# A change to a kernel

A Trainium2 kernel in raw Bass for eight cores. Each change is traced through the code before it is run; then its result is given, and at the end why.

## The inputs

From the reference program:

~~~python
kernel_name = 'mk_hybrid_d1_jaxref_1024_9a2c65'
~~~

The reference program's inputs, by name, type and shape, before any split over the cores:

~~~text
L0_attn_a_x: float32 [16, 2048, 1024]
L0_attn_a_w_q: float32 [1024, 1024]
L0_attn_a_w_k: float32 [1024, 1024]
L0_attn_a_w_v: float32 [1024, 1024]
L0_attn_a_w_o: float32 [1024, 1024]
L0_attn_b_Wqkv: float32 [1024, 3072]
L0_attn_b_bqkv: float32 [3072]
L0_attn_b_Wproj: float32 [1024, 1024]
L0_attn_b_bproj: float32 [1024]
L0_attn_b_gamma: float32 []
L0_ffn_G1_R: float32 [1, 32, 4, 32]
L0_ffn_G2_R: float32 [4, 16, 1, 16]
L0_ffn_G1_I: float32 [1, 32, 4, 32]
L0_ffn_G2_I: float32 [4, 16, 1, 16]
L0_ffn_bias_real: float32 [512]
L0_ffn_bias_imag: float32 [512]
~~~

## The kernel

This version passes the check below. Parts that the changes do not touch are left out, as marked.

~~~python
import contextlib
from math import factorial
import numpy as np
import concourse.bass as bass
import concourse.mybir as mybir
from concourse.bass_utils import run_bass_kernel_spmd
F32 = mybir.dt.float32
BF16 = mybir.dt.bfloat16
AF = mybir.ActivationFunctionType
ALU = mybir.AluOpType
AP = bass.AP
NCORE = 8
SEQ = 2
S = 2048
E = 1024
NT = 16
NPRE = 6
EPS = 1e-5
TWOPI_HI = np.float32(2 * np.pi)
D_HI = np.float32(np.float64(2 * np.pi) - np.float64(TWOPI_HI))
# ... lines 21 to 29 stand in the diff
ARENA = 210944
O_XT = 0
O_YQ = 32768
O_R3 = 65536
O_QK = O_R3
O_V = O_R3 + 32768
O_P = O_R3 + 57344
# ... lines 37 to 44 left out
O_W = O_R4
# ... lines 46 to 49 left out
O_TAB = 167936
O_XR = 184320
O_XH = 196608
O_TMP = 200704
O_R = 208896
XSLOT1 = [O_XR, O_XR + 4096, O_XR + 8192] + [O_QK + 16384 + i * 4096 for i in range(4)]
XSLOT = [O_XR, O_XR + 4096, O_XR + 8192, O_R3 + 65536]
XSLOTB = [O_XR, O_XR + 4096, O_XR + 8192, O_R3 + 57344, O_R3 + 61440]
class Tally:
    def __init__(self):
        self.n = {}
    def up(self, name, by=1):
        self.n[name] = self.n.get(name, 0) + by
# ... lines 63 to 70 stand in the diff
        "os0", "os1", "os2", "os3", "os4", "dec", "dece", "ur", "tm", "te", "sb", "mk", "mk1", "eb", "avm", "dr", "x3",
        "fPE", "fDVE", "fACT")
def build_nc():
    nc = bass.Bass("TRN2", target_bir_lowering=False)
    def din(name, shape, dt=F32):
        return nc.dram_tensor(name, shape, dt, kind="ExternalInput").ap()
    x_in = din("x", [SEQ, S, E])
    wqkv_a = din("wqkv_a", [4, 128, 6144])
# ... lines 79 to 81 left out
    wv_b = din("wv_b", [128, 8192])
    wp_b = din("wp_b", [128, 8192])
    bcol_in = din("bcol", [128, 24])
    bproj = din("bproj", [1, E])
    gam = din("gam", [1, 1])
    aexp = din("aexp", [2, 4, 512, 512])
    bexp = din("bexp", [2, 4, 512, 512])
    bffn = din("bffn", [1, E])
    out_t = nc.dram_tensor("out", [SEQ, S, E], F32, kind="ExternalOutput").ap()
    xscr = nc.dram_tensor("xscr", [SEQ, S, E], F32, kind="Internal").ap()
# ... lines 92 to 97 stand in the diff
            return es.enter_context(nc.sbuf_tensor(name, shape, dt))
        sem = {k: es.enter_context(nc.semaphore("s_" + k)) for k in SEMS}
        ar = sb("arena", [128, ARENA // 2], BF16)
        cpool = sb("cpool", [128, 8])
        identb = sb("identb", [128, 128], BF16)
        bcol = sb("bcol_s", [128, 24])
        bcolb = sb("bcolb", [128, 24], BF16)
        onesb = sb("onesb", [128, 1], BF16)
        qbias = sb("qbias", [128, 8])
        ucol = sb("ucol", [128, 8], BF16)
        c0col = sb("c0col", [128, 1])
        lngc = sb("lngc", [128, 1])
# ... lines 110 to 123 stand in the diff
            return ar[p0:p1, off // 2:off // 2 + n]
        def fv(off, n, p0=0, p1=128):
            return ar[p0:p1, off // 2:off // 2 + 2 * n].bitcast(F32)
        def bank(b, n=512, at=0):
            return ps[:, b * 512 + at:b * 512 + at + n]
        def bankb(b):
            return psb[:, b * 1024:(b + 1) * 1024]
        def xt(c, tok, n):
            return bv(O_XT + (c * 2048 + tok) * 2, n)
        def yq(s, c, at=0, n=512):
            return bv(O_YQ + (s * 4096 + c * 512 + at) * 2, n)
        def mat(off, c, at, n):
# ... lines 136 to 142 stand in the diff
        bvrep = bv(O_R, 1024)
        browf, browb = fv(O_TMP, 1024), fv(O_TMP + 4096, 1024)
        yraw, ysum = fv(O_XH, 512), fv(O_XH + 2048, 512)
        def stag(par, ab):
            return bv(O_STG + (par * 2 + ab) * 1024, 512)
        def sp_program(sy):
# ... lines 149 to 154 left out
            def shuffle(j):
                r = n.up("ro")
                par = (r - 1) % 2
                g, which, s = j // 8, (1 if j % 8 < 4 else 0), j % 4
# ... lines 159 to 190 stand in the diff
                for par in range(2):
                    sy.wait_ge(sem[f"sh{par}"], 128 * 16 * (q + 1))
                sy.wait_ge(sem["vf"], 32 * (q + 1))
                if q == 0:
                    sy.wait_ge(sem["ms"], 12 * 16)
                    sy.wait_ge(sem["bbs"], 16)
                sy.dma_start(out=bv(O_M, 6144), in_=mscr[:, :, :]).then_inc(sem["wm"], 16)
                sy.dma_start(out=browf, in_=AP(bffn.tensor, 0, [[0, 128], [1, 1024]])).then_inc(sem["brow"], 16)
# ... lines 199 to 206 left out
                sy.dma_start(out=fv(XSLOT[3], 1024), in_=x_in[q, 384:512, :]).then_inc(sem["xl3"], 16)
                if q == 0:
                    sy.wait_ge(sem["pcv"], 32)
# ... lines 210 to 233 left out
        def pool_program(g_):
# ... lines 235 to 239 left out
                    g_.wait_ge(sem[k], stage[0])
            def load_group(g):
                g_.dma_start(out=bv(O_W + (g % 2) * 12288, 6144), in_=wqkv_a[g]).then_inc(sem[f"wg{g % 2}"], 16)
# ... lines 243 to 307 stand in the diff
                                     channel_multiplier=-1).then_inc(sem["dec"], 1)
                if q == 0:
                    g_.wait_ge(sem["qm"], NPRE)
                    g_.wait_ge(sem["nma"], 16)
                    g_.wait_ge(sem["bb"], 1)
                    g_.wait_ge(sem["bbs"], 16)
# ... lines 314 to 319 stand in the diff
                                par = j % 2
                                a_, b_ = fv(O_XR + par * 4096, 512), fv(O_XR + par * 4096 + 2048, 512)
                                for jj in ((0, 1) if j == 0 else (j + 1,)):
                                    if jj < 32:
                                        kk, vv, cc = jj // 8, jj // 4 % 2, jj % 4
                                        o = O_XR + (jj % 2) * 4096
                                        g_.dma_start(out=fv(o, 512), in_=aexp[vv, cc, kk * 128:(kk + 1) * 128, :]).then_inc(sem[f"mld{jj % 2}"], 16)
# ... lines 327 to 330 left out
                                    g_.tensor_tensor(out=acc, in0=a_, in1=b_, op=ALU.mult).then_inc(sem["mm"], 1)
                                    g_.wait_ge(sem["mm"], n.up("mm"))
                                else:
                                    g_.tensor_tensor(out=prod, in0=a_, in1=b_, op=ALU.mult).then_inc(sem["mm"], 1)
                                    g_.wait_ge(sem["mm"], n.up("mm"))
                                    g_.tensor_tensor(out=acc, in0=acc, in1=prod, op=ALU.add).then_inc(sem["mm"], 1)
                                    g_.wait_ge(sem["mm"], n.up("mm"))
                        o1, o2, o3 = bv(O_R, 512), bv(O_R + 1024, 512), bv(O_R4 + 30720, 512)
                        if kc:
                            g_.wait_ge(sem["ms"], 48 * kc)
                        g_.tensor_copy(out=o1, in_=real).then_inc(sem["mo"], 1)
                        g_.tensor_tensor(out=prod, in0=real, in1=imag, op=ALU.add).then_inc(sem["mm"], 1)
                        g_.tensor_tensor(out=o3, in0=imag, in1=real, op=ALU.subtract).then_inc(sem["mo"], 1)
                        g_.wait_ge(sem["mm"], n.up("mm"))
                        g_.tensor_scalar(out=o2, in0=prod, scalar1=-1.0, scalar2=None, op0=ALU.mult).then_inc(sem["mo"], 1)
# ... lines 346 to 353 stand in the diff
                g_.wait_ge(sem["vf"], 32 * q + 32)
                load_mat(O_WO, wo_in, "wo")
                if q == 0:
                    load_mat(O_XT, wq_b, "pw1")
                    load_mat(O_XT + 16384, wk_b, "pw1")
                fence()
# ... lines 360 to 374 stand in the diff
                fence()
        def pe_program(t):
            n = Tally()
# ... lines 378 to 383 left out
            def mm(out, lhsT, rhs, c, last=7):
                return t.matmul(out, lhsT, rhs, start=(c == 0), stop=(c == last), skip_group_check=True)
# ... lines 386 to 403 left out
            def half_rope(g, j, ab, b, c):
                which, s = (1 if j < 4 else 0), j % 4
                return mm(bank(b), bv(O_W + (g % 2) * 12288 + ((which * 2 + ab) * 1024 + c * 128) * 2, 128),
                          xt(c, s * 512, 512), c)
            def weight_product(l_, r_, u, b):
                j, h = divmod(u, 2)
                for c in range(8):
                    i = mm(bank(b), mat(l_, c, j * 128, 128), mat(r_, c, h * 512, 512), c)
# ... lines 412 to 418 stand in the diff
                        t.wait_ge(sem["tea"], 48 * q + i - 1)
                    transposes(4 + i % 2, i % 2).then_inc(sem["tpa"], 1)
                    if i % 2 and i >= 3:
                        u = i // 2 - 1
                        t.wait_ge(sem["tea"], 48 * q + i - 1)
                        if u >= 2:
                            t.wait_ge(sem["va"], 8 * q + u - 1)
                        values_a(0, 2 * u, u % 2, 0)
                        values_a(0, 2 * u + 1, u % 2, 1).then_inc(sem["vf"], 1)
                t.wait_ge(sem["tea"], 48 * q + 16)
                t.wait_ge(sem["va"], 8 * q + 6)
# ... lines 430 to 447 stand in the diff
                        t.wait_ge(sem["rpm"], k - 2)
                    for ab in range(2):
# ... lines 450 to 455 stand in the diff
                    t.wait_ge(sem["pcv"], 16)
                def scores(it, kt):
                    g, pp, s = it // 8, it % 8 // 4, it % 4
                    k = q * 512 + it * 16 + kt
                    if kt == 0:
                        for par in range(2):
                            cnt = 4 * (4 * q + g) + 2 + ((s + 2 - par) // 2 if pp == 0 else 2)
# ... lines 463 to 465 left out
                    base = O_QK + ((g % 2) * 2 + pp) * 8192
# ... lines 467 to 478 left out
                def values(it, kt, way, second):
# ... lines 480 to 489 left out
                                t.wait_ge(sem["va"], 8 * (q + 1))
                                if g:
                                    t.wait_ge(sem["vd"], 24 * q + 8 * g)
                    off = O_V + (g % 2) * 12288 + kt * 768 + pp * 384
# ... lines 494 to 519 left out
                                i.then_inc(sem["qm"], 1)
# ... lines 521 to 557 left out
                    t.wait_ge(sem["pw1"], 128)
                    for u in range(16):
                        if u >= 4:
                            t.wait_ge(sem["pcv"], 16 + u - 3)
                        weight_product(O_XT, O_XT + 16384, u, u % 4).then_inc(sem["pcm"], 1)
# ... lines 563 to 568 left out
                    t.wait_ge(sem["rep"], 2)
# ... lines 570 to 572 left out
                    t.wait_ge(sem["pcv"], 32)
# ... lines 574 to 577 left out
                        t.wait_ge(sem["nmb"], 16 * q + i - 2)
                        if 16 * q + i - 3:
                            t.wait_ge(sem["teb"], 16 * q + i - 3)
                        transposes(5, 1).then_inc(sem["tpb"], 1)
# ... lines 582 to 590 left out
                        t.wait_ge(sem["nma"], 48 * q + 16 + i)
                        t.wait_ge(sem["tea"], 48 * q + 16 + i - 1)
                        if i >= 2:
                            t.wait_ge(sem["xf"], 32 * q + i - 1)
                        transposes(4, 0).then_inc(sem["tpa"], 1)
# ... lines 596 to 598 left out
                        t.wait_ge(sem["teb"], 16 * q + i - 2)
# ... lines 600 to 624 left out
                        t.wait_ge(sem["tea"], 48 * q + 16 + i)
# ... lines 626 to 631 left out
                        t.wait_ge(sem["nma"], 48 * q + 32 + i)
                        t.wait_ge(sem["tea"], 48 * q + 32 + i - 1)
                        transposes(4, (i - 1) % 2).then_inc(sem["tpa"], 1)
                    if i >= 2:
                        t.wait_ge(sem["tea"], 48 * q + 32 + i - 1)
# ... lines 637 to 658 left out
                        m.then_inc(sem["sb"], 1)
# ... lines 660 to 679 left out
        def dve_program(v):
            n = Tally()
            stage = [0]
            def fence():
                stage[0] += 1
# ... lines 685 to 707 stand in the diff
            def add_products(x_, b, b1):
                v.wait_ge(sem["fh"], n.up("fh"))
                v.tensor_tensor(out=x_, in0=ps[:, b * 512:(b + 2) * 512], in1=x_, op=ALU.add).then_inc(sem["xh"], 1)
                v.wait_ge(sem["fm"], n.up("fm"))
                v.wait_ge(sem["xh"], n.up("xh"))
                v.tensor_tensor(out=x_.rearrange("p (h c) -> p h c", h=2), in0=AP(ps, b1 * 512, [[4096, 128], [0, 2], [1, 512]]),
                                in1=x_.rearrange("p (h c) -> p h c", h=2), op=ALU.add).then_inc(sem["xf"], 1)
            def link(inst):
                inst.then_inc(sem["tv"], 1)
# ... lines 717 to 763 stand in the diff
                par, s = r % 2, j % 4
                cos_ = fv(O_TAB + s * 2048, 512)
                sin_ = fv(O_TAB + 8192 + s * 2048, 512)
                v.wait_ge(sem["qm"], r + 1)
                if r:
                    v.wait_ge(sem["ro"], r)
                v.tensor_tensor(out=tq_[0], in0=bank(pa), in1=cos_, op=ALU.mult)
                v.tensor_tensor(out=tq_[1], in0=bank(pb), in1=sin_, op=ALU.mult)
                v.tensor_tensor(out=tq_[2], in0=bank(pa), in1=sin_, op=ALU.mult)
                v.tensor_tensor(out=tq_[3], in0=bank(pb), in1=cos_, op=ALU.mult).then_inc(sem["rpm"], 1)
                v.wait_ge(sem["rpm"], r + 1)
                if r >= 2:
                    v.wait_ge(sem[f"sh{par}"], 128 * (r // 2))
# ... lines 777 to 797 stand in the diff
                        v.wait_ge(sem["yt"], q * 32 + it)
                    v.tensor_copy(out=yraw[0:64, :], in_=bank(4)[0:64, :])
# ... lines 800 to 802 left out
                def scale(it):
# ... lines 804 to 808 left out
                for it in range(32):
# ... lines 810 to 814 left out
                    if it < 24:
                        g, j = it // 8 + 1, it % 8
                        v.wait_ge(sem["vf"], 32 * q + 8 + it + 1)
                        off = O_V // 2 + (g % 2) * 6144 + 2 * j * 384
# ... lines 819 to 824 left out
                    v.tensor_copy(out=bkrep, in_=AP(bcolb, 8, [[24, 128], [1, 8], [0, 128]])).then_inc(sem["rep"], 1)
# ... lines 826 to 829 left out
                for i in range(NT + 1):
                    if i < NT:
                        x_ = fv(XSLOT[i % 4], 1024)
# ... lines 833 to 837 left out
                    if i >= 1:
                        v.wait_ge(sem["tea"], 48 * q + 16 + i)
                        at = O_XT // 2 + (i - 1) * 128
# ... lines 841 to 845 left out
                    if i >= 1:
                        x_ = fv(XSLOT[(i - 1) % 4], 1024)
# ... lines 848 to 852 left out
                            v.wait_ge(sem["tpb"], 16 * q + i - 1)
# ... lines 854 to 860 left out
                    v.wait_ge(sem["tea"], 48 * q + 32 + i + 1)
                    o = O_XT4 + (i % 2) * 2048
                    sum_parts(bv(O_XS + (i % 2) * 1024, 512), bv(o, 512), bv(o + 1024, 512))
                def add_ffn(i):
                    x_ = fv(XSLOTB[i % 5], 1024)
                    v.wait_ge(sem["pa"], 32 * q + 16 + i + 1)
                    add_products(x_, 6, (q * 68 + min((i + 3) // 4, 3) * 17) % 2)
                for s in range(4):
                    for d in range(4):
                        kt = 4 * s + d
                        u = q * 68 + s * 17 + 1 + kt
                        blk = bank(u % 2, 128, d * 128)
# ... lines 873 to 875 left out
                        v.wait_ge(sem["sb"], q * 64 + s * 16 + kt + 1)
# ... lines 877 to 883 left out
                    for qt in range(4):
                        i = 4 * s + qt
                        x_ = fv(XSLOTB[i % 5], 1024)
# ... lines 887 to 897 left out
                            v.wait_ge(sem["tpa"], 48 * q + 32 + i - 1)
# ... lines 899 to 907 left out
        def act_program(c):
            n = Tally()
            stage = [0]
            def fence():
                stage[0] += 1
# ... lines 913 to 925 stand in the diff
                c.activation(out=AP(ar, O_XT // 2 + tile * 128, [[ARENA // 2, 128], [2048, 8], [1, 128]]), in_=bankb(b),
                             func=AF.Copy).then_inc(sem["te" + a], 1)
            c.wait_ge(sem["init"], 2)
            for q in range(SEQ):
                def values_out(u):
                    c.wait_ge(sem["vf"], 32 * q + u + 1)
                    c.activation(out=AP(ar, O_V // 2 + 2 * u * 384, [[ARENA // 2, 128], [192, 4], [128, 2], [1, 64]]),
# ... lines 933 to 953 stand in the diff
                    c.wait_ge(sem["lg"], n.up("lg"))
                    c.wait_ge(sem["dec"], 1)
                    c.activation(out=dmat[:, :], in_=dmat[:, :], func=AF.Exp, scale=lngc[:, 0:1]).then_inc(sem["dece"], 1)
                    for u in range(16):
                        j, h = divmod(u, 2)
                        c.wait_ge(sem["pcm"], u + 1)
                        c.activation(out=bv(O_QK + 16384 + j * 2048 + h * 1024, 512), in_=bank(2 + u % 2),
                                     func=AF.Copy).then_inc(sem["pcv"], 1)
                for k in range(q * 512, (q + 1) * 512):
# ... lines 963 to 966 left out
                    c.activation(out=bv(O_P + (k % 6) * 2048, 1024), in_=ps[:, b * 512:(b + 2) * 512], func=AF.Exp,
                                 scale=0.125).then_inc(sem["ex"], 1)
                fence()
                if q == 0:
                    for u in range(16):
                        c.wait_ge(sem["pcm"], 16 + u + 1)
                        c.activation(out=mat(O_MQK, u // 2, (u % 2) * 512, 512), in_=bank(u % 4), func=AF.Copy).then_inc(sem["pcv"], 1)
# ... lines 974 to 985 stand in the diff
                        if (i - 3) % 4 == 3:
                            if i == 6 and q == 0:
                                c.wait_ge(sem["colv"], 1)
                            for oc in range(8):
                                c.wait_ge(sem["qpm"], n.up("qpm"))
# ... lines 991 to 996 stand in the diff
                for s in range(4):
                    u = q * 68 + s * 17
                    c.wait_ge(sem["tm"], q * 4 + s + 1)
                    c.activation(out=fv(O_TQ, 512), in_=bank(u % 2), func=AF.Identity, bias=c0col[:, 0:1]).then_inc(sem["te"], 1)
                    for kt in range(16):
                        k = q * 64 + s * 16 + kt
                        c.wait_ge(sem["sb"], k + 1)
                        if 4 * s <= kt < 4 * s + 4:
# ... lines 1005 to 1012 stand in the diff
                        i = 4 * s + qt
# ... lines 1014 to 1022 stand in the diff
        block.sync(sp_program)
        block.gpsimd(pool_program)
# ... lines 1025 to 1033 left out
def kernel(L0_attn_a_x, L0_attn_a_w_q, L0_attn_a_w_k, L0_attn_a_w_v, L0_attn_a_w_o,
# ... lines 1035 to 1041 left out
    def expand(G1, G2):
        t1 = np.transpose(G1[0], (1, 2, 0))
        Ae = np.broadcast_to(t1[:, :, None, :, None],
                             (4, 32, 16, 32, 16)).reshape(4, 512, 512)
        t2 = np.transpose(G2[:, :, 0, :], (0, 2, 1))
# ... lines 1047 to 1057 left out
    wqkv_a = np.stack([np.concatenate(split(wq, g) + split(wk, g) + [tiles(np.transpose(wv[g * 256:(g + 1) * 256]))], axis=1)
# ... lines 1059 to 1065 left out
        "wv_b": tiles(np.transpose(wb[:, 2048:3072])),
        "wp_b": tiles(np.asarray(L0_attn_b_Wproj, f32)),
# ... lines 1068 to 1083 left out
~~~

## The check

Each version is built for the chip and then run in the instruction-level simulator with its race detector on. The run must end, and the outputs must be finite and agree with the reference within bounds. A version can fail by a data race, a semaphore race, a deadlock, NaN or inf, wrong values, a read of memory that it has not written, or a refusal by the build. The simulator fills memory that was never written with NaN and refuses most reads of bytes that still belong to an earlier tile. The race detector takes semaphore waits and drains, with what follows from them, as order. Queue order serves between TensorE's matmuls and transposes, except in the row-tile case below; on another engine it does not order a compute instruction's write after an earlier compute instruction's read, whatever the distance. It also counts as data races, when nothing orders them, two engines on one PSUM bank and 32-partition quadrant, reads included; two matmuls from different row tiles of one tiling mode into one bank and quadrant; and two Pool instructions in which different Q7 cores both read or both write the same 16 partitions, the cores being counted from each operand's start partition. A wait on an engine's compute instruction covers its earlier compute instructions. Most reads of SBUF or PSUM bytes last written under another tensor's name are refused, padding included.

## Change 1, to the kernel above

~~~diff
--- before.py
+++ after.py
@@ -21,9 +21,10 @@
 D_LO = np.float32(np.float64(2 * np.pi) - np.float64(TWOPI_HI) - np.float64(D_HI))
 PI_HI = np.float32(np.pi)
 INV2PI = np.float32(1.0 / np.float64(TWOPI_HI))
-R32_64 = np.float64(10000.0) ** (np.float64(1) / 32)
-R32_HI = np.float32(R32_64)
-R32_LO = np.float32(R32_64 - np.float64(R32_HI))
+TP_A = float(np.float32(np.floor(np.float64(TWOPI_HI) * 512) / 512))
+TP_B = float(np.float32(np.float64(TWOPI_HI) - np.float64(TP_A)))
+TO_INT = 12582912.0
+FREQ = [float(np.float32(np.float64(10000.0) ** (np.float64(i) / 32))) for i in range(32)]
 CS = [float(np.float32((-1) ** k / factorial(2 * k + 1))) for k in range(11)]
 CC = [float(np.float32((-1) ** k / factorial(2 * k))) for k in range(12)]
 CVALS = [0.125, 0.03125, -0.5, -1.0]
@@ -63,8 +64,8 @@
         return self.n[name]
     def at(self, name):
         return self.n.get(name, 0)
-SEMS = ("init", "bias", "xl0", "xl1", "xl2", "xl3", "xl4", "xl5", "xl6", "bn", "ag", "nmr", "sta", "stb", "lg", "rsa", "rsb", "nma", "nmb",
-        "tpa", "tpb", "tea", "teb", "tabi", "tv", "pv", "freq", "tabg", "tabl", "wg0", "wg1", "pw0", "pw1", "pcm", "pcv",
+SEMS = ("init", "bias", "xl0", "xl1", "xl2", "xl3", "xl4", "xl5", "xl6", "bn", "sta", "stb", "lg", "veps", "rsl", "rsa", "rsb", "nma", "nmb",
+        "tpa", "tpb", "tea", "teb", "tabi", "tv", "tabg", "tabs", "tabl", "wv0", "wg0", "wg1", "pwp", "pwv", "pw1", "pcm", "pcv",
         "wvps", "mqs", "bb", "bbv", "bbs", "colm", "colv", "rep", "bprow", "vf", "va", "vd", "qm", "rpm", "ro",
         "sh0", "sh1", "sm", "ex", "av", "rc", "hv", "hf", "yn", "yt", "mld0", "mld1", "mm", "mo", "ms", "vones", "wo", "wm", "wq", "wvp",
         "brow", "om", "xo", "fh", "fm", "xh", "xsu", "xf", "pa", "pb", "vm", "ve", "qpm", "qe", "ss0", "ss1", "ss2", "ss3",
@@ -92,6 +93,7 @@
     mscr = nc.dram_tensor("mscr", [128, 4, 1536], BF16, kind="Internal").ap()
     mqkscr = nc.dram_tensor("mqkscr", [128, 8, 1024], BF16, kind="Internal").ap()
     wvpscr = nc.dram_tensor("wvpscr", [128, 8, 1024], BF16, kind="Internal").ap()
+    tabscr = nc.dram_tensor("tabscr", [2, 128, 512], F32, kind="Internal").ap()
     bbscr = nc.dram_tensor("bbscr", [1, E], F32, kind="Internal").ap()
     with contextlib.ExitStack() as es:
         def sb(name, shape, dt=F32):
@@ -110,14 +112,12 @@
         fcol = sb("fcol", [128, 1])
         bnst = sb("bnst", [128, 4 * 12])
         mv = sb("mv", [128, 8])
-        nmean = sb("nmean", [128, 2])
-        nmr = sb("nmr", [128, 2])
-        rstd = sb("rstd", [128, 8])
+        nmr = sb("nmr", [128, 4])
+        rstd = sb("rstd", [128, 4])
         recb = sb("recb", [128, 2])
         dmat = sb("dmat", [128, 128])
         ps = es.enter_context(nc.psum_tensor("ps", [128, 4096], F32))
         psb = ps[:, :].bitcast(BF16)
-        epsc = cpool[:, 7:8]
         for i, c_ in enumerate(CVALS):
             nc.const_aps.register(F32, float(np.float32(c_)), cpool[:, i:i + 1])
         def bv(off, n, p0=0, p1=128):
@@ -136,7 +136,6 @@
             return bv(off + (c * 1024 + at) * 2, n)
         tq_ = [fv(O_TMP + i * 2048, 512) for i in range(4)]
         cosg, sing = fv(O_STG, 512), fv(O_STG + 2048, 512)
-        tw = fv(O_P + 8192, 512, 0, 1)
         twt = fv(O_P + 8192, 512)
         bprow = fv(O_R4 + 28672, 1024, 0, 1)
         bkrep = bv(O_XH + 2048, 1024)
@@ -159,32 +158,33 @@
                 sy.wait_ge(sem["ro"], r)
                 for hh in range(4):
                     base = O_QK + (((g % 2) * 2 + hh // 2) * 2 + which) * 4096 + s * 1024
-                    for ab in range(2):
+                    for ab in range(1 if j < NPRE else 2):
                         p0 = (hh % 2) * 64 + ab * 32
                         sy.dma_start(out=bv(base, 512, p0, p0 + 32),
                                      in_=stag(par, ab)[32 * hh:32 * hh + 32, :]).then_inc(sem[f"sh{par}"], 16)
-            sy.dma_start(out=bcol[:, :], in_=bcol_in[:, :]).then_inc(sem["bias"], 16)
-            sy.dma_start(out=lngc[:, :], in_=AP(gam.tensor, 0, [[0, 128], [1, 1]])).then_inc(sem["bias"], 16)
-            sy.dma_start(out=bprow[:, :], in_=bproj[0:1, :]).then_inc(sem["bprow"], 16)
             for q in range(SEQ):
                 for i in range(NT):
                     if i >= 7:
                         sy.wait_ge(sem["nma"], 48 * q + i - 6)
                     sy.dma_start(out=fv(XSLOT1[i % 7], 1024), in_=x_in[q, i * 128:(i + 1) * 128, :]).then_inc(sem[f"xl{i % 7}"], 16)
                 if q == 0:
-                    sy.wait_ge(sem["tabg"], 1)
-                    for blk in range(4):
-                        for rep in range(4):
-                            for src, off in ((cosg, 0), (sing, 8192)):
-                                sy.dma_start(out=fv(O_TAB + off + blk * 2048, 512, rep * 32, rep * 32 + 32),
-                                             in_=src[blk * 32:blk * 32 + 32, :]).then_inc(sem["tabl"], 16)
+                    sy.dma_start(out=bcol[:, :], in_=bcol_in[:, :]).then_inc(sem["bias"], 16)
+                    sy.dma_start(out=lngc[:, :], in_=AP(gam.tensor, 0, [[0, 128], [1, 1]])).then_inc(sem["bias"], 16)
+                    sy.dma_start(out=bprow[:, :], in_=bproj[0:1, :]).then_inc(sem["bprow"], 16)
+                    for k, tab in ((1, sing), (0, cosg)):
+                        sy.wait_ge(sem["tabg"], 2 - k)
+                        sy.dma_start(out=tabscr[k], in_=tab).then_inc(sem["tabs"], 16)
+                        sy.wait_ge(sem["tabs"], 16 * (2 - k))
+                        for r in range(4):
+                            sy.dma_start(out=fv(O_TAB + k * 8192, 2048, r * 32, r * 32 + 32),
+                                         in_=AP(tabscr.tensor, k * 65536, [[512, 32], [16384, 4], [1, 512]])).then_inc(sem["tabl"], 16)
+                for j in range(NPRE):
+                    shuffle(j)
+                if q == 0:
+                    sy.wait_ge(sem["bbv"], 1)
+                    sy.dma_start(out=bbscr[0:1, :], in_=bprow[:, :]).then_inc(sem["bbs"], 16)
                     sy.wait_ge(sem["pcv"], 16)
                     sy.dma_start(out=wvpscr[:, :, :], in_=bv(O_QK + 16384, 8192)).then_inc(sem["wvps"], 16)
-                    sy.wait_ge(sem["bbv"], 1)
-                    sy.dma_start(out=bbscr[0:1, :], in_=bprow[:, :]).then_inc(sem["bbs"], 16)
-                for j in range(NPRE):
-                    shuffle(j)
-                if q == 0:
                     sy.wait_ge(sem["wvps"], 16)
                 for j in range(NPRE, 32):
                     shuffle(j)
@@ -243,65 +243,57 @@
             def load_mat(off, src, name):
                 for h in range(4):
                     g_.dma_start(out=bv(off + h * 4096, 2048), in_=src[:, h * 2048:(h + 1) * 2048]).then_inc(sem[name], 16)
+            def deviation(ab, slot):
+                k, r = ab * 4 + slot * 2, ab * 2 + slot
+                a = "ab"[ab]
+                g_.wait_ge(sem["st" + a], n.up("st" + a))
+                g_.tensor_scalar(out=rstd[:, r:r + 1], in0=mv[:, k + 1:k + 2], scalar1=float(EPS), scalar2=None,
+                                 op0=ALU.add).then_inc(sem["veps"], 1)
+                g_.wait_ge(sem["veps"], n.up("veps"))
+                return g_.tensor_tensor(out=rstd[:, r:r + 1], in0=rstd[:, r:r + 1], in1=cpool[:, 2:3], op=ALU.pow)
+            def deviation1(i):
+                ab, slot = i % 4 // 2, i % 2
+                deviation(ab, slot).then_inc(sem["rsl"], 1)
+                g_.wait_ge(sem["rsl"], n.up("rsl"))
+                k, r = ab * 4 + slot * 2, ab * 2 + slot
+                g_.tensor_scalar(out=nmr[:, r:r + 1], in0=mv[:, k:k + 1], scalar1=-1.0, scalar2=rstd[:, r:r + 1],
+                                 op0=ALU.mult, op1=ALU.mult).then_inc(sem["rs" + "ab"[ab]], 1)
             def value_ones():
                 g_.memset(AP(ar, O_V // 2 + 64, [[ARENA // 2, 128], [192, 64], [1, 64]]), 1.0).then_inc(sem["vones"], 1)
-            def link(inst):
-                inst.then_inc(sem["pv"], 1)
-                g_.wait_ge(sem["pv"], n.up("pv"))
-            def tw_mul(w):
-                ah, al = tw[0:1, 1:w + 1], tw[0:1, 41:41 + w]
-                sh, sl = tw[0:1, w:w + 1], tw[0:1, 40 + w:41 + w]
-                t1 = tw[0:1, 80:80 + w]; t2 = tw[0:1, 96:96 + w]
-                u1 = tw[0:1, 112:112 + w]; u2 = tw[0:1, 128:128 + w]
-                e1 = tw[0:1, 144:144 + w]
-                link(g_.tensor_scalar_mul(out=u1, in0=ah, scalar1=4097.0))
-                link(g_.tensor_tensor(out=u2, in0=u1, in1=ah, op=ALU.subtract))
-                link(g_.tensor_tensor(out=t1, in0=u1, in1=u2, op=ALU.subtract))
-                link(g_.tensor_tensor(out=t2, in0=ah, in1=t1, op=ALU.subtract))
-                sc1, sc2 = t1[:, w - 1:w], t2[:, w - 1:w]
-                link(g_.tensor_scalar(out=e1, in0=t1, scalar1=sc1, scalar2=None, op0=ALU.mult))
-                link(g_.tensor_scalar(out=u2, in0=ah, scalar1=sh, scalar2=None, op0=ALU.mult))
-                link(g_.tensor_tensor(out=e1, in0=e1, in1=u2, op=ALU.subtract))
-                for a, b in ((t1, sc2), (t2, sc1), (t2, sc2), (ah, sl), (al, sh)):
-                    link(g_.tensor_scalar(out=u1, in0=a, scalar1=b, scalar2=None, op0=ALU.mult))
-                    link(g_.tensor_tensor(out=e1, in0=e1, in1=u1, op=ALU.add))
-                link(g_.tensor_tensor(out=u1, in0=u2, in1=e1, op=ALU.add))
-                link(g_.tensor_tensor(out=t1, in0=u1, in1=u2, op=ALU.subtract))
-                link(g_.tensor_tensor(out=tw[0:1, 41 + w:41 + 2 * w], in0=e1, in1=t1, op=ALU.subtract))
-                link(g_.tensor_copy(out=tw[0:1, w + 1:2 * w + 1], in_=u1))
+            for blk in range(4):
+                if blk:
+                    g_.wait_ge(sem["tabi"], blk)
+                g_.iota(tq_[0][blk * 32:blk * 32 + 32, :], [[1, 512]], base=512 * blk, channel_multiplier=0,
+                        allow_small_or_imprecise_dtypes=True).then_inc(sem["tabi"], 1)
+            g_.wait_ge(sem["tabi"], 4)
             for i, c_ in enumerate(CVALS):
                 g_.memset(cpool[:, i:i + 1], float(np.float32(c_)))
-            g_.memset(epsc, float(EPS))
             g_.memset(onesb[:, :], 1.0)
             g_.memset(identb[:, :], 1.0).then_inc(sem["init"], 1)
             g_.wait_ge(sem["init"], 1)
             g_.affine_select(identb[:, :], identb[:, :], [[-1, 128]], ALU.is_equal, 0.0, base=0,
                              channel_multiplier=1).then_inc(sem["init"], 1)
-            load_group(0)
-            g_.memset(twt[:, 0:256], 0.0).then_inc(sem["tabi"], 1)
-            g_.wait_ge(sem["tabi"], 1)
-            g_.memset(tw[0:1, 0:1], 1.0)
-            g_.memset(tw[0:1, 1:2], float(R32_HI))
-            g_.memset(tw[0:1, 41:42], float(R32_LO)).then_inc(sem["tabi"], 1)
-            for blk in range(4):
-                g_.wait_ge(sem["tabi"], 2 + blk)
-                g_.iota(tq_[0][blk * 32:blk * 32 + 32, :], [[1, 512]], base=512 * blk, channel_multiplier=0,
-                        allow_small_or_imprecise_dtypes=True).then_inc(sem["tabi"], 1)
-            g_.wait_ge(sem["tabi"], 6)
+            g_.dma_start(out=bv(O_W + 8192, 2048), in_=wqkv_a[0, :, 4096:6144]).then_inc(sem["wv0"], 16)
             g_.iota(dmat[:, :], [[1, 128]], base=0, channel_multiplier=-1,
                     allow_small_or_imprecise_dtypes=True).then_inc(sem["dec"], 1)
-            g_.wait_ge(sem["tabi"], 6)
-            for w in (1, 2, 4, 8, 16):
-                tw_mul(w)
-            g_.tensor_copy(out=tw[0:1, 0:32], in_=tw[0:1, 0:32]).then_inc(sem["freq"], 1)
             for q in range(SEQ):
                 if q:
                     load_group(0)
                 value_ones()
-                if q == 0:
-                    load_mat(O_YQ, wv_b, "pw0")
-                    load_mat(O_YQ + 16384, wp_b, "pw0")
-                load_group(1)
+                if q:
+                    load_group(1)
+                for i in range(NT):
+                    deviation1(i)
+                    if q == 0 and i == 3:
+                        g_.dma_start(out=bv(O_W, 4096), in_=wqkv_a[0, :, 0:4096]).then_inc(sem["wg0"], 16)
+                    if q == 0 and i == 7:
+                        load_mat(O_YQ + 16384, wp_b, "pwp")
+                    if q == 0 and i == 10:
+                        for k in range(4):
+                            g_.dma_start(out=AP(ar, O_YQ // 2 + k * 256, [[ARENA // 2, 128], [1024, 8], [1, 256]]),
+                                         in_=AP(wv_b.tensor, k * 256, [[8192, 128], [1024, 8], [1, 256]])).then_inc(sem["pwv"], 16)
+                    if q == 0 and i == 13:
+                        load_group(1)
                 if q == 0:
                     g_.wait_ge(sem["dece"], 1)
                     g_.affine_select(dmat[:, :], dmat[:, :], [[1, 128]], ALU.is_ge, 0.0, base=0,
@@ -314,6 +306,9 @@
                     real, imag, prod = fv(O_R4 + 28672, 512), fv(O_XR + 8192, 512), fv(O_XR + 10240, 512)
                     j = 0
                     for kc in range(4):
+                        if kc == 2:
+                            g_.wait_ge(sem["qm"], 8)
+                            load_group(2)
                         for var in range(2):
                             acc = (real, imag)[var]
                             for c in range(4):
@@ -346,8 +341,9 @@
                         g_.wait_ge(sem["mo"], n.up("mo", 3))
                         for h, o in enumerate((o1, o2, o3)):
                             g_.dma_start(out=mscr[:, kc, 512 * h:512 * h + 512], in_=o).then_inc(sem["ms"], 16)
-                g_.wait_ge(sem["qm"], 32 * q + 8)
-                load_group(2)
+                if q:
+                    g_.wait_ge(sem["qm"], 32 * q + 8)
+                    load_group(2)
                 g_.wait_ge(sem["qm"], 32 * q + 16)
                 load_group(3)
                 g_.wait_ge(sem["qm"], 32 * q + 32)
@@ -360,15 +356,18 @@
                 g_.wait_ge(sem["brow"], 32 * (q + 1))
                 for i in range(NT + 1):
                     if i < NT:
+                        deviation(0, i % 2).then_inc(sem["rsa"], 1)
                         x_ = fv(XSLOT[i % 4], 1024)
                         g_.wait_ge(sem["nma"], 48 * q + 16 + i + 1)
                         g_.tensor_tensor(out=x_, in0=x_, in1=browf, op=ALU.add).then_inc(sem["pa"], 1)
                     if i >= 1:
+                        deviation(1, (i - 1) % 2).then_inc(sem["rsb"], 1)
                         x_ = fv(XSLOT[(i - 1) % 4], 1024)
                         g_.wait_ge(sem["nmb"], 16 * q + i)
                         g_.tensor_tensor(out=x_, in0=x_, in1=browb, op=ALU.add).then_inc(sem["pb"], 1)
                 fence()
                 for i in range(NT):
+                    deviation(0, i % 2).then_inc(sem["rsa"], 1)
                     x_ = fv(XSLOTB[i % 5], 1024)
                     g_.wait_ge(sem["nma"], 48 * q + 32 + i + 1)
                     g_.tensor_tensor(out=x_, in0=x_, in1=browf, op=ALU.add).then_inc(sem["pa"], 1)
@@ -412,7 +411,10 @@
                 return i
             t.wait_ge(sem["init"], 2)
             for q in range(SEQ):
-                t.wait_ge(sem["wg0"], 16 * n.up("wg0"))
+                if q:
+                    t.wait_ge(sem["wg0"], 16 * n.at("wg0") + 16)
+                else:
+                    t.wait_ge(sem["wv0"], 16)
                 for i in range(NT):
                     t.wait_ge(sem["nma"], 48 * q + i + 1)
                     if i >= 2:
@@ -430,18 +432,7 @@
                 values_a(0, 14, 1, 0)
                 values_a(0, 15, 1, 1).then_inc(sem["vf"], 1)
                 n.up("vf", 8)
-                if q == 0:
-                    t.wait_ge(sem["pw0"], 128)
-                    for u in range(16):
-                        if u >= 2:
-                            t.wait_ge(sem["pcv"], u - 1)
-                        weight_product(O_YQ, O_YQ + 16384, u, 2 + u % 2).then_inc(sem["pcm"], 1)
-                    t.wait_ge(sem["va"], 8)
-                    t.wait_ge(sem["rep"], 1)
-                    for h in range(2):
-                        for c in range(8):
-                            i = mm(bank(h), bvrep[:, c * 128:(c + 1) * 128], mat(O_YQ + 16384, c, h * 512, 512), c)
-                    i.then_inc(sem["bb"], 1)
+                t.wait_ge(sem["wg0"], 16 * n.up("wg0"))
                 for j in range(NPRE):
                     k = n.up("qm")
                     if j >= 2:
@@ -450,6 +441,20 @@
                         for c in range(8):
                             i = half_rope(0, j, ab, ((7, 6), (4, 5))[j % 2][ab], c)
                     i.then_inc(sem["qm"], 1)
+                if q == 0:
+                    t.wait_ge(sem["va"], 8)
+                    t.wait_ge(sem["pwp"], 64)
+                    t.wait_ge(sem["rep"], 1)
+                    for h in range(2):
+                        for c in range(8):
+                            i = mm(bank(h), bvrep[:, c * 128:(c + 1) * 128], mat(O_YQ + 16384, c, h * 512, 512), c)
+                    i.then_inc(sem["bb"], 1)
+                    for u in range(16):
+                        if u == 0:
+                            t.wait_ge(sem["pwv"], 64)
+                        if u >= 2:
+                            t.wait_ge(sem["pcv"], u - 1)
+                        weight_product(O_YQ, O_YQ + 16384, u, 2 + u % 2).then_inc(sem["pcm"], 1)
                 t.wait_ge(sem["va"], 8 * (q + 1))
                 if q == 0:
                     t.wait_ge(sem["bbv"], 1)
@@ -685,23 +690,18 @@
                 v.drain().then_inc(sem["fDVE"], 1)
                 for k in ("fPE", "fACT"):
                     v.wait_ge(sem[k], stage[0])
-            def stats(x_, ab, slot, first=False):
+            def stats(x_, ab, slot):
                 for h in range(2):
                     v.bn_stats(out=bnst[:, ab * 24 + slot * 12 + h * 6:ab * 24 + slot * 12 + h * 6 + 6],
                                in_=x_[:, h * 512:(h + 1) * 512]).then_inc(sem["bn"], 1)
                 v.wait_ge(sem["bn"], n.up("bn", 2))
                 k = ab * 4 + slot * 2
-                i = v.bn_aggr(out=mv[:, k:k + 2], in_=bnst[:, ab * 24 + slot * 12:ab * 24 + slot * 12 + 12])
-                if first:
-                    i.then_inc(sem["ag"], 1)
-                    v.wait_ge(sem["ag"], n.up("ag"))
-                    i = v.tensor_scalar(out=nmean[:, slot:slot + 1], in0=mv[:, k:k + 1], scalar1=-1.0, scalar2=None, op0=ALU.mult)
-                i.then_inc(sem["sta" if ab == 0 else "stb"], 1)
+                v.bn_aggr(out=mv[:, k:k + 2], in_=bnst[:, ab * 24 + slot * 12:ab * 24 + slot * 12 + 12]).then_inc(sem["sta" if ab == 0 else "stb"], 1)
             def norm(x_, ab, slot, xh):
-                k = ab * 4 + slot * 2
+                k, r = ab * 4 + slot * 2, ab * 2 + slot
                 a = "ab"[ab]
                 v.wait_ge(sem["rs" + a], n.up("rs" + a))
-                v.tensor_scalar(out=bv(O_XH + xh * 2048, 1024), in0=x_, scalar1=mv[:, k:k + 1], scalar2=rstd[:, k + 1:k + 2],
+                v.tensor_scalar(out=bv(O_XH + xh * 2048, 1024), in0=x_, scalar1=mv[:, k:k + 1], scalar2=rstd[:, r:r + 1],
                                 op0=ALU.subtract, op1=ALU.mult).then_inc(sem["nm" + a], 1)
             def sum_parts(out, in0, in1):
                 v.tensor_tensor(out=out, in0=in0, in1=in1, op=ALU.add).then_inc(sem["xsu"], 1)
@@ -717,47 +717,49 @@
                 v.wait_ge(sem["tv"], n.up("tv"))
             def first_stats(q, i):
                 v.wait_ge(sem[f"xl{i % 7}"], 16 * n.up(f"xl{i % 7}"))
-                if i >= 2:
-                    v.wait_ge(sem["nma"], 48 * q + i - 1)
-                stats(fv(XSLOT1[i % 7], 1024), 0, i % 2, True)
-                n.up("rsa")
+                if i >= 4:
+                    v.wait_ge(sem["nma"], 48 * q + i - 3)
+                stats(fv(XSLOT1[i % 7], 1024), i % 4 // 2, i % 2)
+                n.up("rsa" if i % 4 < 2 else "rsb")
             def tables():
                 pos, ang, red, aux = tq_[0], tq_[1], tq_[2], tq_[3]
-                v.wait_ge(sem["tabi"], 6)
-                v.wait_ge(sem["freq"], 1)
+                v.memset(twt[0:32, 0:32], 0.0).then_inc(sem["tv"], 1)
+                v.wait_ge(sem["tv"], n.up("tv"))
+                for i in range(32):
+                    m = v.memset(twt[0:1, i:i + 1], FREQ[i])
+                link(m)
                 link(v.transpose(out=twt[0:32, 256:288], in_=twt[0:32, 0:32]))
                 for blk in range(4):
-                    link(v.tensor_copy(out=fcol[blk * 32:blk * 32 + 32, :], in_=twt[0:32, 256:257]))
+                    m = v.tensor_copy(out=fcol[blk * 32:blk * 32 + 32, :], in_=twt[0:32, 256:257])
+                link(m)
+                v.wait_ge(sem["tabi"], 4)
                 link(v.tensor_scalar(out=ang, in0=pos, scalar1=fcol[:, 0:1], scalar2=None, op0=ALU.mult))
-                link(v.tensor_copy(out=red, in_=ang))
-                for k in range(21, -1, -1):
-                    M = float(np.float32(TWOPI_HI * np.float32(2.0 ** k)))
-                    link(v.tensor_single_scalar(out=aux, in_=red, scalar=M, op=ALU.is_ge))
-                    link(v.scalar_tensor_tensor(out=red, in0=aux, scalar=-M, in1=red, op0=ALU.mult, op1=ALU.add))
-                    if k in (18, 14, 10, 6):
-                        first_stats(0, 12 + (18 - k) // 4)
-                def add_multiple(c):
-                    link(v.scalar_tensor_tensor(out=red, in0=aux, scalar=c, in1=red, op0=ALU.mult, op1=ALU.add))
-                link(v.tensor_single_scalar(out=aux, in_=red, scalar=float(PI_HI), op=ALU.is_gt))
-                add_multiple(-float(TWOPI_HI))
-                link(v.tensor_tensor(out=aux, in0=ang, in1=red, op=ALU.subtract))
-                link(v.tensor_scalar_mul(out=aux, in0=aux, scalar1=float(INV2PI)))
-                add_multiple(-float(D_HI))
-                add_multiple(-float(D_LO))
-                link(v.tensor_single_scalar(out=aux, in_=red, scalar=float(PI_HI), op=ALU.is_gt))
-                add_multiple(-float(TWOPI_HI))
-                add_multiple(-float(D_HI))
-                link(v.tensor_single_scalar(out=aux, in_=red, scalar=-float(PI_HI), op=ALU.is_lt))
-                add_multiple(float(TWOPI_HI))
-                add_multiple(float(D_HI))
+                cnt = pos
+                link(v.tensor_scalar(out=aux, in0=ang, scalar1=float(INV2PI) / 2048.0, scalar2=TO_INT, op0=ALU.mult, op1=ALU.add))
+                link(v.tensor_scalar(out=aux, in0=aux, scalar1=-TO_INT, scalar2=None, op0=ALU.add))
+                link(v.scalar_tensor_tensor(out=red, in0=aux, scalar=-2048.0 * TP_A, in1=ang, op0=ALU.mult, op1=ALU.add))
+                link(v.scalar_tensor_tensor(out=red, in0=aux, scalar=-2048.0 * TP_B, in1=red, op0=ALU.mult, op1=ALU.add))
+                link(v.tensor_scalar(out=cnt, in0=red, scalar1=float(INV2PI), scalar2=TO_INT, op0=ALU.mult, op1=ALU.add))
+                link(v.tensor_scalar(out=cnt, in0=cnt, scalar1=-TO_INT, scalar2=None, op0=ALU.add))
+                link(v.scalar_tensor_tensor(out=red, in0=cnt, scalar=-TP_A, in1=red, op0=ALU.mult, op1=ALU.add))
+                link(v.scalar_tensor_tensor(out=red, in0=cnt, scalar=-TP_B, in1=red, op0=ALU.mult, op1=ALU.add))
+                link(v.scalar_tensor_tensor(out=cnt, in0=aux, scalar=2048.0, in1=cnt, op0=ALU.mult, op1=ALU.add))
+                link(v.scalar_tensor_tensor(out=red, in0=cnt, scalar=-float(D_HI), in1=red, op0=ALU.mult, op1=ALU.add))
+                link(v.scalar_tensor_tensor(out=red, in0=cnt, scalar=-float(D_LO), in1=red, op0=ALU.mult, op1=ALU.add))
                 link(v.tensor_tensor(out=aux, in0=red, in1=red, op=ALU.mult))
+                first_stats(0, 0)
+                first_stats(0, 1)
                 link(v.tensor_scalar(out=sing, in0=aux, scalar1=CS[10], scalar2=None, op0=ALU.mult))
                 for k in range(9, 0, -1):
                     link(v.scalar_tensor_tensor(out=sing, in0=sing, scalar=CS[k], in1=aux, op0=ALU.add, op1=ALU.mult))
-                link(v.scalar_tensor_tensor(out=sing, in0=sing, scalar=CS[0], in1=red, op0=ALU.add, op1=ALU.mult))
+                    if k % 2 == 0:
+                        first_stats(0, 6 - k // 2)
+                v.scalar_tensor_tensor(out=sing, in0=sing, scalar=CS[0], in1=red, op0=ALU.add, op1=ALU.mult).then_inc(sem["tabg"], 1)
                 link(v.tensor_scalar(out=cosg, in0=aux, scalar1=CC[11], scalar2=None, op0=ALU.mult))
                 for k in range(10, 0, -1):
                     link(v.scalar_tensor_tensor(out=cosg, in0=cosg, scalar=CC[k], in1=aux, op0=ALU.add, op1=ALU.mult))
+                    if k % 2 == 0:
+                        first_stats(0, 11 - k // 2)
                 v.tensor_scalar_add(out=cosg, in0=cosg, scalar1=CC[0]).then_inc(sem["tabg"], 1)
             def rope(j, pa, pb):
                 r = n.up("ro") - 1
@@ -777,21 +779,22 @@
                 v.tensor_tensor(out=stag(par, 0), in0=tq_[0], in1=tq_[1], op=ALU.subtract)
                 v.tensor_tensor(out=stag(par, 1), in0=tq_[2], in1=tq_[3], op=ALU.add).then_inc(sem["ro"], 1)
             v.wait_ge(sem["init"], 2)
-            v.wait_ge(sem["bias"], 32)
             for q in range(SEQ):
-                for i in range(NT if q else 12):
+                if q == 0:
+                    tables()
+                for i in range(0 if q else 11, NT):
                     first_stats(q, i)
                 if q == 0:
+                    v.wait_ge(sem["bias"], 32)
                     link(v.tensor_copy(out=bcolb[:, :], in_=bcol[:, :]))
                     v.tensor_copy(out=bvrep, in_=AP(bcolb, 16, [[24, 128], [1, 8], [0, 128]])).then_inc(sem["rep"], 1)
-                    tables()
-                    v.wait_ge(sem["tabl"], 16 * 32)
+                    v.wait_ge(sem["tabl"], 16 * 8)
                 for j in range(NPRE):
                     rope(j, *((7, 6), (4, 5))[j % 2])
-                    if j == 0 and q == 0:
-                        v.wait_ge(sem["bb"], 1)
-                        v.wait_ge(sem["bprow"], 16)
-                        v.tensor_tensor(out=bprow, in0=ps[0:1, 0:1024], in1=bprow, op=ALU.add).then_inc(sem["bbv"], 1)
+                if q == 0:
+                    v.wait_ge(sem["bb"], 1)
+                    v.wait_ge(sem["bprow"], 16)
+                    v.tensor_tensor(out=bprow, in0=ps[0:1, 0:1024], in1=bprow, op=ALU.add).then_inc(sem["bbv"], 1)
                 def take(it):
                     v.wait_ge(sem["av"], q * 512 + 16 * (it + 1))
                     if q * 32 + it:
@@ -913,13 +916,6 @@
                 c.drain().then_inc(sem["fACT"], 1)
                 for k in ("fPE", "fDVE"):
                     c.wait_ge(sem[k], stage[0])
-            def deviation(ab, slot):
-                k = ab * 4 + slot * 2
-                a = "ab"[ab]
-                c.wait_ge(sem["st" + a], n.up("st" + a))
-                c.activation(out=rstd[:, k:k + 1], in_=mv[:, k + 1:k + 2], func=AF.Ln, bias=epsc).then_inc(sem["lg"], 1)
-                c.wait_ge(sem["lg"], n.up("lg"))
-                c.activation(out=rstd[:, k + 1:k + 2], in_=rstd[:, k:k + 1], func=AF.Exp, scale=-0.5).then_inc(sem["rs" + a], 1)
             def turn(ab, b, tile):
                 a = "ab"[ab]
                 c.wait_ge(sem["tp" + a], n.up("tp" + a))
@@ -933,21 +929,25 @@
                                  in_=bank(u % 2), func=AF.Copy).then_inc(sem["va"], 1)
                 for i in range(NT + 1):
                     if i < NT:
-                        slot = i % 2
-                        deviation(0, slot)
-                        c.wait_ge(sem["rsa"], n.at("sta"))
-                        c.activation(out=nmr[:, slot:slot + 1], in_=nmean[:, slot:slot + 1], func=AF.Copy,
-                                     scale=rstd[:, 2 * slot + 1:2 * slot + 2]).then_inc(sem["nmr"], 1)
-                        c.wait_ge(sem["nmr"], n.up("nmr"))
+                        r, rs = i % 4, "rs" + "ab"[i % 4 // 2]
+                        c.wait_ge(sem[rs], n.up(rs))
                         if i >= 2:
                             c.wait_ge(sem["tpa"], 48 * q + i - 1)
-                        c.activation(out=bv(O_XH + slot * 2048, 1024), in_=fv(XSLOT1[i % 7], 1024), func=AF.Identity,
-                                     scale=rstd[:, 2 * slot + 1:2 * slot + 2], bias=nmr[:, slot:slot + 1]).then_inc(sem["nma"], 1)
+                        c.activation(out=bv(O_XH + i % 2 * 2048, 1024), in_=fv(XSLOT1[i % 7], 1024), func=AF.Identity,
+                                     scale=rstd[:, r:r + 1], bias=nmr[:, r:r + 1]).then_inc(sem["nma"], 1)
                     if i >= 1:
                         turn(0, 4 + (i - 1) % 2, i - 1)
                     if i >= 4 and i % 2 == 0:
                         values_out(i // 2 - 2)
                 values_out(7)
+                for j in range(NPRE):
+                    r = n.up("ro", 1 if j else 1 + 26 * q)
+                    par, which, s = (r - 1) % 2, (1 if j < 4 else 0), j % 4
+                    c.wait_ge(sem["ro"], r)
+                    for hh in range(4):
+                        p0 = (hh % 2) * 64 + 32
+                        c.dma_start(out=bv(O_QK + ((hh // 2) * 2 + which) * 4096 + s * 1024, 512, p0, p0 + 32),
+                                    in_=stag(par, 1)[32 * hh:32 * hh + 32, :]).then_inc(sem[f"sh{par}"], 16)
                 if q == 0:
                     c.wait_ge(sem["bias"], 32)
                     c.activation(out=lngc[:, :], in_=lngc[:, :], func=AF.Ln).then_inc(sem["lg"], 1)
@@ -974,12 +974,8 @@
                 for i in range(NT + 3):
                     if i >= 3:
                         turn(1, 5, i - 3)
-                    if 2 <= i <= NT + 1:
-                        deviation(1, i % 2)
                     if 1 <= i <= NT:
                         turn(0, 4, i - 1)
-                    if i < NT:
-                        deviation(0, i % 2)
                     if i >= 3:
                         c.wait_ge(sem["vm"], n.up("vm"))
                         c.activation(out=mat(O_VB, i - 3, 0, 1024), in_=ps[:, 3072:4096], func=AF.Copy).then_inc(sem["ve"], 1)
@@ -991,6 +987,8 @@
                                 c.activation(out=yq((i - 3) // 4, oc), in_=bank((0, 1, 6, 7)[oc % 4]), func=AF.Identity,
                                              bias=qbias[:, oc:oc + 1]).then_inc(sem["qe"], 1)
                 fence()
+                n.up("rsa", 32)
+                n.up("rsb", 16)
                 def turn_b(i):
                     c.wait_ge(sem["tpa"], n.up("tpa"))
                     c.activation(out=bv(O_XT4 + (i % 2) * 2048, 1024), in_=bankb(4), func=AF.Copy).then_inc(sem["tea"], 1)
@@ -1005,8 +1003,6 @@
                             c.wait_ge(sem["mk"], q * 16 + kt + 1)
                         c.activation(out=bv(O_PT + kt * 1024, 512), in_=bank((u + 1 + kt) % 2), func=AF.Exp,
                                      scale=0.03125).then_inc(sem["eb"], 1)
-                        if s and kt == 2:
-                            deviation(0, (4 * s - 1) % 2)
                     if s:
                         turn_b(4 * s - 2)
                     for qt in range(4):
@@ -1014,9 +1010,7 @@
                         if qt < 3:
                             if i >= 1:
                                 turn_b(i - 1)
-                            deviation(0, i % 2)
                 turn_b(14)
-                deviation(0, 1)
                 turn_b(15)
                 fence()
         block = es.enter_context(nc.Block())
~~~

### Trace

1. Hunks in order.
 - Constants: `TP_A`, `TP_B`, `TO_INT`, `FREQ` replace the R32 pair.
 - SEMS: `ag`, `nmr`, `pv`, `freq`, `pw0` go; `veps`, `rsl`, `tabs`, `wv0`, `pwp`, `pwv` come.
 - DRAM `tabscr`; `nmr` and `rstd` become 4 columns; `nmean` and `epsc` go.
 - SP: shuffles j<6 send only ab=0; bias loads move later; the tables go through `tabscr`; `bbscr` and `wvpscr` follow the shuffles.
 - Pool: computes the deviations, issues iota first, splits group 0, reorders weight loads, moves `load_group(2)` into kc==2.
 - PE: rope, then `bb`, then weight products.
 - DVE: four statistic slots, new range reduction, `first_stats` inside `tables()`.
 - ACT: deviations removed; ab=1 shuffle DMAs added.

2. Four slots. Can DVE overwrite `mv` or `bnst` while they are in use? Tile i uses column (i%4//2)*4+(i%2)*2. For tile 4, `v.wait_ge(sem["nma"], 48 * q + i - 3)` gives nma≥1, so tile 0 has left ACT. ACT waited for rs, which Pool raises after reading `mv`, and Pool waited for `sta`, raised by the `bn_aggr` that read `bnst`. Tile 15 needs nma≥12, which is tile 11. Pool's new `rstd`/`nmr` writes follow the stat semaphore of the new tile, hence that same nma.

3. Counts of rs. Pool raises per q: phase 1, 8 on rsa and 8 on rsb; phase 2, 16 and 16; phase 3, 16 on rsa. Totals are 40 and 24. DVE counts 8/8 in `first_stats`, and its norms consume the rest. ACT counts 8/8 and then `n.up("rsa", 32)`, `n.up("rsb", 16)`. All three reach 40/24 before q=1. One engine raises each in order, so no wait is ambiguous.

4. Read after write on Pool. `tensor_scalar` to `rstd`, wait `veps`, then pow in place; wait `rsl`; then `nmr`. The exponent `cpool[:, 2:3]` is CVALS[2] = -0.5, written before the `init` memset whose wait covers it. (var+eps)^-0.5 is the right quantity, and nmr is -mean*rstd. All operands are [128,1] in SBUF. The Trainium skill does not say whether Pool executes pow; no printed line forbids it.

5. Q7 core overlap. The iotas start at partitions 0, 32, 64, 96, so counted from the start partition they use cores 0 and 1, while the `cpool` memsets use all cores. `g_.wait_ge(sem["tabi"], 4)` stands before the memsets, and the iotas wait for each other.

6. Start of `tables()`. A 32×32 zero memset is waited for, then 32 one-element memsets, the last linked; the transpose reads only that block and writes columns 256:288; four copies to `fcol`, the last linked. Everything read has been written. `pos` comes from iota after tabi≥4, and becomes `cnt` only after the linked `ang`.

7. Range reduction. ang reaches about 2047*7500 = 1.54e7, below 2^24. aux = round(ang/2π/2048) ≤ 1193, 11 bits. TP_A = 3216/512 = 201/32, 8 bits; TP_B is a 12-bit multiple of 2^-21. The products take 19 and 23 bits, so they are exact; the differences are multiples of ulp(ang) or finer and fit in 24 bits. The second stage has cnt ≤ about 1024 and is also exact. The total count is about 2.44e6. The D_HI term adds up to 0.43, so |red| can reach about 3.57 with no later folding. Is the series enough there? The next cosine term is 3.57^24/24! ≈ 3e-11. Values hold. The FREQ values are correctly rounded powers, which the old high-low product approximated.

8. Order of statistics. The calls are 0, 1; k=8,6,4,2 give 2,3,4,5; k=10..2 give 6..10; then range(11,16). Each tile occurs once, in order, matching Pool's loop. Stall check: stats 10 need nma≥7; ACT, PE and Pool need nothing from `cosg`, and PE's values need only `wv0`, issued before the loop.

9. Table route. `sing` is complete at tabg 1, `cosg` at 2. SP waits 1, writes tabscr[1], waits tabs 16, issues four loads; then 2 and tabs 32. Source `[[512, 32], [16384, 4], [1, 512]]` puts row blk*32+p at column blk*512 of partition p, the same layout as the removed loop. [32,2048] against [32,4,512] is like the passing `mscr[:, :, :]` into `bv(O_M, 6144)`. Eight loads give 128, equal to `16 * 8`. Rope overwrites O_STG only after that, which implies the `tabscr` reads are over.

10. Split shuffle. SP sends 4 and ACT 4 DMAs per j: 8*16 = 128 as before. ACT's r runs 1..6, then 6+27 = 33 for q=1, equal to 32+1. DVE's rope r=2 waits sh0≥128, all of j=0 from both queues; j=2 cannot raise sh0 before that wait. For r=5, sh1≥256 is full before j=5. Two queues on one semaphore therefore leave no ambiguous wait.

11. Reordered loads. `wv0` fills O_W+8192..12288 and wg0 fills O_W..8192, disjoint. PE waits `wv0` before values and wg0 16 before rope; in q=1 it waits `n.at + 16` and then counts. pwp and pwv each reach 64 before use. `load_group(2)` at kc==2 waits qm 8, when group 0's last rope is done; PE reaches j=6,7 without Pool's matrix work, so the wait ends.

12. PE, DVE, ACT around `bb`. PE raises `bb` on banks 0,1 after va 8; the products use banks 2,3 under pcv. DVE reaches `bb` after rope 5, and ACT reaches pcm after ro 6. PE's bbv wait follows the products. SP sends the shuffles before waiting for bbv, so DVE's sh waits are met. ACT writes O_QK+16384 after the tiles there are consumed; shuffles j<6 end at O_QK+16384. No cycle appears.

13. Later phases. Does Pool's order match DVE's? Pool: sta(i), nma(i), stb(i-1), nmb(i-1). The printed skeleton of DVE has tile i first, then tile i-1 in the second half; the exact calls are left out. Phase 3 is sta(i), nma(i), pa(i), and `add_ffn` waits pa after that. `rstd` for tile i+2 is written after its stats, which come after norm i on DVE.

14. The forecast is a pass. The riskiest access is the two-queue staging read, closed by the full-count wait `128 * (r // 2)`. Remaining risks are pow on Pool and the left-out DVE lines of phases 2 and 3.

Verdict before the run: it passes the check (chance of passing: 77 in 100).

### Result

The version passed the check.

## Why change 1 passed

A near version failed with a data race:

~~~text
RaceCondition: Single-core race (core 0)
READ(arena) without proper synchronization with prior op WRITE(arena) that updates s_wg0 to 48, but this READ only waited on s_wg0 >= 32. The prior op is SDMA packets on SWDGE queue 0 (qPoolDynamic) engines 0,1,2,3,4,5,6,7,8,9,10,11,12,13,14,15 (#101 on engine 0).
Prior Instruction I-1636 :  PL DMACopy out=[dt.bfloat16@arena_set+67584:[[105472, 128], [1, 6144]]] in=[dt.float32@wqkv_a_set:[[6144, 128], [1, 6144]]] queue=qPoolDynamic mode=Copy oob_is_err=True cce_op=AluOpType.bypass single_packet=False ant_dge_precooked=False  update:S[s_wg0]+=16
[cut]
~~~

From that version to this one:

~~~diff
--- before.py
+++ after.py
@@ -412,5 +412,8 @@
             t.wait_ge(sem["init"], 2)
             for q in range(SEQ):
-                t.wait_ge(sem["wg0" if q else "wv0"], 16)
+                if q:
+                    t.wait_ge(sem["wg0"], 16 * n.at("wg0") + 16)
+                else:
+                    t.wait_ge(sem["wv0"], 16)
                 for i in range(NT):
                     t.wait_ge(sem["nma"], 48 * q + i + 1)
~~~

The easiest place to break was PE's first read of the weight slot at `O_W` in the second sequence. `wg0` is never cleared in the printed code. In the first sequence it rises to 16 with the split load and to 32 with `load_group(2)`; `load_group(0)` in the second sequence raises it to 48.

This version waits on `16 * n.at("wg0") + 16`. The message's `>= 32` fits a PE tally of 2, so the wait is 48, and the later `n.up("wg0")` waits for the same 48. In the first sequence `wv0` ≥ 16 covers the value columns, and `wg0` ≥ 16 comes before the rope matmuls.

The near version differed only in `t.wait_ge(sem["wg0" if q else "wv0"], 16)`. With q=1 that 16 was long met. Its message names the write: I-1636, 6144 columns at arena element 67584, "updates s_wg0 to 48", against a read that "only waited on s_wg0 >= 32". The width and the value 48 fit `load_group(0)` of q=1. The reader is not named; it is likely `values_a`, whose body is left out.

The deciding rule is the message's: a read of DMA-written bytes is covered by a wait for the count that this DMA reaches, its own engine's or one that reaches it through other engines' waits, and not by a wait for a lower count of that semaphore. The DMA page of the Trainium skill also makes the full increment the sign that the data has landed.

The trace in hindsight. The forecast was right. Step 11 decided it: "in q=1 it waits n.at + 16 and then counts" is the line that the near version lacked, though the step never worked out 48. Step 14 named another access, "the two-queue staging read", as the riskiest.

Recounted and holding: rsa 40 and rsb 24 in step 3, tabl 128 in step 9, 8*16 = 128 and r = 33 in step 10.

Step 4 left pow on Pool open, and step 13 guessed at DVE's order in the left-out phases 2 and 3. The pass settles both for the build and the simulator; on a chip they are not run. In step 11, the claim that PE reaches j=6,7 also rested partly on left-out lines.

To carry over. When a load is split or a first-pass wait moves to a new semaphore, recompute the old semaphore's total for the next pass of the loop: a constant that suits the first pass is already met on the second, and the refilled buffer can be read before its DMA lands.
